# A change to a kernel

A Trainium2 kernel in raw Bass. Each change is traced through the code before it is run; then its result is given, and at the end why.

## The inputs

From the reference program:

~~~python
kernel_name = 'mk_decoder_postln_d2_seqx_r4_038e91'
~~~

The reference program's inputs, by name, type and shape:

~~~text
x: float32 [32, 256, 256]
ctx_1024: float32 [32, 77, 256]
mask_BxS2_ik0: int32 [32, 77]
L0_attn_Wq: float32 [256, 256]
L0_attn_bq: float32 [256]
L0_attn_Wk: float32 [256, 256]
L0_attn_bk: float32 [256]
L0_attn_Wv: float32 [256, 256]
L0_attn_bv: float32 [256]
L0_attn_Wo: float32 [256, 256]
L0_attn_bo: float32 [256]
L0_xattn_w_q: float32 [256, 256]
L0_xattn_w_kv: float32 [256, 512]
L0_xattn_w_proj: float32 [256, 256]
L0_xattn_b_proj: float32 [256]
L0_xattn_g_x: float32 [256]
L0_xattn_b_x: float32 [256]
L0_xattn_g_kv: float32 [256]
L0_xattn_b_kv: float32 [256]
L0_ffn_attn_mask: bool [1024, 1024]
L0_ffn_Wg: float32 [256, 16]
L0_ffn_Wq: float32 [16, 256, 64]
L0_ffn_bq: float32 [16, 64]
L0_ffn_Wkv: float32 [16, 256, 128]
L0_ffn_bkv: float32 [16, 128]
L0_ffn_Wo: float32 [16, 64, 256]
L0_ffn_bo: float32 [256]
L0_ffn_ln_g: float32 [256]
L0_ffn_ln_b: float32 [256]
L1_attn_g: float32 [256]
L1_attn_W_in: float32 [1024, 256]
L1_attn_W_out: float32 [256, 512]
L1_attn_conv_w: float32 [512, 4]
L1_attn_conv_b: float32 [512]
L1_attn_W_x: float32 [33, 512]
L1_attn_W_dt: float32 [512, 1]
L1_attn_b_dt: float32 [512]
L1_attn_A_log: float32 [512, 16]
L1_attn_D: float32 [512]
L1_xattn_Wq: float32 [256, 256]
L1_xattn_bq: float32 [256]
L1_xattn_Wk: float32 [256, 256]
L1_xattn_bk: float32 [256]
L1_xattn_Wv: float32 [256, 256]
L1_xattn_bv: float32 [256]
L1_xattn_Wo: float32 [256, 256]
L1_xattn_bo: float32 [256]
L1_ffn_w_gate: float32 [1024, 256]
L1_ffn_w_up: float32 [1024, 256]
L1_ffn_w_down: float32 [256, 1024]
~~~

## The kernel

This version passes the check below. Parts that the changes do not touch are left out, as marked.

~~~python
import concourse.bass as bass
from concourse import mybir
from contextlib import ExitStack
fp32 = mybir.dt.float32
bf16 = mybir.dt.bfloat16
i32 = mybir.dt.int32
ALU = mybir.AluOpType
ACT = mybir.ActivationFunctionType
AX = mybir.AxisListType
P = 128
B = 32
S = 256
D = 256
T = S // P
C = D // P
H = 16
# ... lines 17 to 29 left out
    def sb(self, name, shape, dt=fp32):
        return self.ctx.enter_context(self.nc.sbuf_tensor(f"{self.name}_{name}", shape, dt))
    def ps(self, name, shape, dt=fp32):
        return self.ctx.enter_context(self.nc.psum_tensor(f"{self.name}_{name}", shape, dt))
    def sem(self, name):
        return self.nc.alloc_semaphore(name=f"{self.name}_{name}")
# ... lines 36 to 39 left out
        self.eng, self.sem, self.per_turn, self.done, self.turn = eng, sem, per_turn, 0, None
# ... lines 41 to 60 left out
def in_turns(eng, step, turns, per, around, link=None):
# ... lines 62 to 87 left out
        link(v.scalar_tensor_tensor(out=rest[:, :] if k == 1 else out[:, :], in0=parts[:, k, :],
                                    scalar=pick[:, k:k + 1], in1=rest[:, :], op0=ALU.mult, op1=ALU.add))
class FeedForwardWeights:
    def __init__(self, st, wgu_d, wd_d, ident_d):
        self.I = I = wd_d.shape[0]
        self.ident = st.sb("ident", [P, P])
# ... lines 94 to 105 left out
def linear_attention(nc, x_in, x_out, wqT, bq, wkvT, bkv, woT, bo, ident_d, blocks_d):
    PER = 4
    def at_least(eng, sem_, n):
        if type(n) is not int or n > 0:
            eng.wait_ge(sem_, n)
    def number(j, b):
        return PER * j + b
    with Stage(nc, "la") as st:
        sb, ps, sem = st.sb, st.ps, st.sem
        ident = sb("ident", [P, P])
# ... lines 116 to 122 left out
        minus_half = sb("minus_half", [P, T])
# ... lines 124 to 137 left out
        stats = sb("stats", [P, 2, T, 6])
        mv = sb("mv", [P, 2, T, 2])
        veps = sb("veps", [P, 2, T])
        rstd = sb("rstd", [P, 2, T])
# ... lines 142 to 156 left out
        oT_made, oT_copied, biased = sem("oT_made"), sem("oT_copied"), sem("biased")
        proj_made, res_added = sem("proj_made"), sem("res_added")
        var_ready, rstd_ready, y_ready = sem("var_ready"), sem("rstd_ready"), sem("y_ready")
# ... lines 160 to 287 left out
        def _(pool):
            def add_bias(j, b):
                pool.wait_ge(xT_made, number(j, b) + 1)
                pool.tensor_tensor(x[:, b], x[:, b], bo_r[:, :].unsqueeze(1).broadcast_to([P, T, D]), ALU.add).then_inc(biased, 1)
            def root(j, b):
# ... lines 293 to 295 left out
                pool.tensor_tensor(rstd[:, p], veps[:, p], minus_half[:, :], ALU.pow).then_inc(rstd_ready, 1)
# ... lines 297 to 307 left out
        def _(dve):
# ... lines 309 to 312 left out
            def residual(j, b):
                p = b % 2
                dve.wait_ge(proj_made, number(j, b) + 1)
                dve.wait_ge(biased, number(j, b) + 1)
                dve.tensor_tensor(r[:, p], pY[:, :, :], x[:, b], ALU.add).then_inc(res_added, 1)
                dve.wait_ge(res_added, number(j, b) + 1)
# ... lines 319 to 325 left out
            def finish(j, b):
                p = b % 2
                dve.wait_ge(rstd_ready, number(j, b) + 1)
                dve.wait_ge(y_stored[p], 32 * j + 16 * (b // 2 + 1))
                for t in range(T):
                    last = dve.tensor_scalar(y[:, p, t, :], r[:, p, t, :], mv[:, p, t, 0:1], rstd[:, p, t:t + 1],
                                             ALU.subtract, ALU.mult)
                last.then_inc(y_ready, 1)
# ... lines 334 to 363 left out
def cross_attention(nc, name, x_in, x_out, ctx_d, wq_d, wkv_d, wo_d, bo_d, ident_d, heads_d,
# ... lines 365 to 373 left out
    with Stage(nc, name) as st:
        sb, ps, sem = st.sb, st.ps, st.sem
        ident = sb("ident", [P, P])
# ... lines 377 to 397 left out
        minus_half = sb("minus_half", [P, 3])
        minus_one = sb("minus_one", [P, 3])
# ... lines 400 to 428 left out
        stats = sb("stats", [P, 2, T, 6])
        mv = sb("mv", [P, 2, T, 2])
        veps = sb("veps", [P, 2, T])
        neg = sb("neg", [P, 2, T])
        rstd = sb("rstd", [P, 2, T])
        shift = sb("shift", [P, 2, T])
# ... lines 435 to 453 left out
        oT_made, oT_ready, proj_made, res_added = sem("oT_made"), sem("oT_ready"), sem("proj_made"), sem("res_added")
        var_ready, rstd_ready, y_ready = sem("var_ready"), sem("rstd_ready"), sem("y_ready")
# ... lines 456 to 469 left out
        def batches(eng, batch, link=None):
# ... lines 471 to 477 left out
        def _(sp):
# ... lines 479 to 488 left out
            def spread_v(n, meanwhile=None):
# ... lines 490 to 493 left out
                for i, (lo, hi) in enumerate(pieces):
                    if meanwhile is not None and i == 8:
                        sp.wait_ge(res_added, meanwhile)
# ... lines 497 to 527 left out
        def _(pe):
# ... lines 529 to 561 left out
            def project_q(j, b, two_before):
                if two_before is not None:
                    pe.wait_ge(res_added, number(*two_before) + 1)
# ... lines 565 to 612 left out
            def project_out(j, b, ahead):
                pe.wait_ge(oT_ready, 2 * number(j, b) + 2)
                if ahead is not None:
                    pe.wait_ge(q_copied, number(*ahead) + 1)
                for t in range(T):
                    for c in range(C):
                        last = pe.matmul(pG[0][:, t * D:(t + 1) * D], oT[:, b % 2, c, t * P:(t + 1) * P], wo[:, c, :],
                                         start=(c == 0), stop=(c == C - 1))
                last.then_inc(proj_made, 1)
            def batch(this, nxt, after, before, two_before, three_before):
# ... lines 623 to 638 left out
                if before is not None:
                    if nxt is None:
                        pe.wait_ge(res_added, number(*two_before) + 1)
# ... lines 642 to 664 left out
            pe.wait_ge(res_added, B - 1)
            project_out(*last_batch, None)
        @block.scalar
        def _(act):
# ... lines 669 to 751 left out
            def finish(j, b):
                p = b % 2
                act.wait_ge(rstd_ready, number(j, b) + 1)
                act.wait_ge(y_stored[p], 32 * j + 16 * (b // 2 + 1))
                for t in range(T):
                    last = act.activation(y[:, p, t, :], r[:, p, t, :], ACT.Identity, bias=shift[:, p, t:t + 1], scale=rstd[:, p, t:t + 1])
                last.then_inc(y_ready, 1)
# ... lines 759 to 783 left out
        def _(pool):
# ... lines 785 to 791 left out
            def divide(j, b, u):
# ... lines 793 to 796 left out
                pool.tensor_tensor(prob[:, u % 2, 0:HC * CTX].rearrange("p (h s) -> p h s", h=HC), e[:, u % 2].rearrange("p (h s) -> p h s", h=HC),
                                   rec_head[:, u, :].unsqueeze(2).broadcast_to([P, HC, CTX]), ALU.mult).then_inc(p_ready, 1)
# ... lines 799 to 808 left out
            def add_bias(j, b):
                pool.wait_ge(n_ready if normed else xT_made, number(j, b) + 1)
                pool.tensor_tensor(x[:, b], x[:, b], bo[:, :].unsqueeze(1).broadcast_to([P, T, D]), ALU.add).then_inc(bias_added, 1)
# ... lines 812 to 824 left out
            def rstd_of(j, b):
# ... lines 826 to 830 left out
                pool.tensor_tensor(shift[:, p], neg[:, p], rstd[:, p], ALU.mult).then_inc(rstd_ready, 1)
# ... lines 832 to 849 left out
        def _(dve):
# ... lines 851 to 865 left out
            def unit(j, b, u):
# ... lines 867 to 870 left out
                dve.tensor_tensor(low[:, u % 2].rearrange("p (g h s) -> p g h s", g=4, h=2), s,
                                  m.unsqueeze(3).broadcast_to([P, 4, 2, CTX]), ALU.subtract).then_inc(low_ready, 1)
# ... lines 873 to 894 left out
            def residual(j, b):
# ... lines 896 to 901 left out
                dve.sem_inc(res_added, 1)
# ... lines 903 to 940 left out
def cross_attention_in_halves(nc, name, x_in, x_out, ctx_d, wq_d, wkv_d, wo_d, bo_d, ident_d, heads_d,
# ... lines 942 to 951 left out
    with Stage(nc, name) as st:
        sb, ps, sem = st.sb, st.ps, st.sem
        ident = sb("ident", [P, P])
# ... lines 955 to 975 left out
        minus_half = sb("minus_half", [P, 3])
        minus_one = sb("minus_one", [P, 3])
# ... lines 978 to 1006 left out
        stats = sb("stats", [P, 2, T, 6])
        mv = sb("mv", [P, 2, T, 2])
        veps = sb("veps", [P, 2, T])
        neg = sb("neg", [P, 2, T])
        rstd = sb("rstd", [P, 2, T])
        shift = sb("shift", [P, 2, T])
# ... lines 1013 to 1032 left out
        oT_made, oT_ready, proj_made, res_added = sem("oT_made"), sem("oT_ready"), sem("proj_made"), sem("res_added")
        var_ready, rstd_ready, y_ready = sem("var_ready"), sem("rstd_ready"), sem("y_ready")
# ... lines 1035 to 1048 left out
        def batches(eng, batch, link=None):
# ... lines 1050 to 1056 left out
        def _(sp):
# ... lines 1058 to 1067 left out
            def spread_v(n, meanwhile=None):
# ... lines 1069 to 1072 left out
                for i, (lo, hi) in enumerate(pieces):
                    if meanwhile is not None and i == 8:
                        sp.wait_ge(res_added, meanwhile)
# ... lines 1076 to 1108 left out
        def _(pe):
# ... lines 1110 to 1142 left out
            def project_q(j, b, two_before):
                if two_before is not None:
                    pe.wait_ge(res_added, number(*two_before) + 1)
# ... lines 1146 to 1193 left out
            def project_out(j, b, ahead):
                pe.wait_ge(oT_ready, 2 * number(j, b) + 2)
                if ahead is not None:
                    pe.wait_ge(q_copied, number(*ahead) + 1)
                for t in range(T):
                    for c in range(C):
                        last = pe.matmul(pG[0][:, t * D:(t + 1) * D], oT[:, b % 2, c, t * P:(t + 1) * P], wo[:, c, :],
                                         start=(c == 0), stop=(c == C - 1))
                last.then_inc(proj_made, 1)
            def batch(this, nxt, after, before, two_before, three_before):
# ... lines 1204 to 1219 left out
                if before is not None:
                    if nxt is None:
                        pe.wait_ge(res_added, number(*two_before) + 1)
# ... lines 1223 to 1246 left out
            pe.wait_ge(res_added, B - 1)
            project_out(*last_batch, None)
        @block.scalar
        def _(act):
# ... lines 1251 to 1333 left out
            def finish(j, b):
                p = b % 2
                act.wait_ge(rstd_ready, number(j, b) + 1)
                act.wait_ge(y_stored[p], 32 * j + 16 * (b // 2 + 1))
                for t in range(T):
                    last = act.activation(y[:, p, t, :], r[:, p, t, :], ACT.Identity, bias=shift[:, p, t:t + 1], scale=rstd[:, p, t:t + 1])
                last.then_inc(y_ready, 1)
# ... lines 1341 to 1366 left out
        def _(pool):
# ... lines 1368 to 1374 left out
            def divide(j, b, u):
# ... lines 1376 to 1379 left out
                pool.tensor_tensor(prob[:, u % 2, 0:HC * CTX].rearrange("p (h s) -> p h s", h=HC), e[:, u % 2].rearrange("p (h s) -> p h s", h=HC),
                                   rec_head[:, u, :].unsqueeze(2).broadcast_to([P, HC, CTX]), ALU.mult).then_inc(p_ready, 1)
# ... lines 1382 to 1391 left out
            def add_bias(j, b):
                pool.wait_ge(n_ready if normed else xT_made, number(j, b) + 1)
                pool.tensor_tensor(x[:, b], x[:, b], bo[:, :].unsqueeze(1).broadcast_to([P, T, D]), ALU.add).then_inc(bias_added, 1)
# ... lines 1395 to 1407 left out
            def rstd_of(j, b):
# ... lines 1409 to 1413 left out
                pool.tensor_tensor(shift[:, p], neg[:, p], rstd[:, p], ALU.mult).then_inc(rstd_ready, 1)
# ... lines 1415 to 1432 left out
        def _(dve):
# ... lines 1434 to 1448 left out
            def unit(j, b, u):
# ... lines 1450 to 1453 left out
                dve.tensor_tensor(low[:, u % 2].rearrange("p (g h s) -> p g h s", g=4, h=2), s,
                                  m.unsqueeze(3).broadcast_to([P, 4, 2, CTX]), ALU.subtract).then_inc(low_ready, 1)
# ... lines 1456 to 1483 left out
            def residual(j, b):
# ... lines 1485 to 1490 left out
                dve.sem_inc(res_added, 1)
# ... lines 1492 to 1531 left out
def expert_attention(nc, x_in, x_out, wg_d, wq_d, wkv_d, wo_d, bqkv_d, bo_d, ln_d, ident_d, iota_d, posmask_d,
                     sum4_d, pick4_d):
    E, F, SP, G8, NG = H, 64, 4, 8, 8
    NT = NG * G8
    NU = NT // 2
# ... lines 1537 to 1541 left out
    def at_least(eng, sem_, n):
        if n > 0:
            eng.wait_ge(sem_, n)
    with Stage(nc, "ea") as outer:
        ident = outer.sb("ident", [P, P])
# ... lines 1547 to 1558 left out
        ln_gb = outer.sb("ln_gb", [P, 2, D])
# ... lines 1560 to 1577 left out
        with Stage(nc, "route") as st:
# ... lines 1579 to 1602 left out
            x_loaded = [sem(f"x_loaded{g}") for g in range(NG)]
# ... lines 1604 to 1740 left out
        with Stage(nc, "expert") as st:
# ... lines 1742 to 1758 left out
            out_made, out_copied, chain = sem("out_made"), sem("out_copied"), sem("chain")
# ... lines 1760 to 1764 left out
            def _(sp):
                for e in range(WS, E):
                    sp.wait_ge(out_made, e - WS + 1)
                    load_expert(sp, e)
            @block.tensor
            def _(pe):
# ... lines 1771 to 1790 left out
                def spread(e):
                    pe.wait_ge(prob_ready, e + 1)
                    at_least(pe, av_ready, e)
# ... lines 1794 to 1797 left out
                def output(e):
                    pe.wait_ge(av_ready, e + 1)
                    at_least(pe, out_copied, e)
# ... lines 1801 to 1804 left out
                    last.then_inc(out_made, 1)
# ... lines 1806 to 1824 left out
            def _(act):
# ... lines 1826 to 1828 left out
                def values(e):
                    act.wait_ge(v_made, e + 1)
                    at_least(act, av_ready, e - 1)
# ... lines 1832 to 1836 left out
                def output(e):
                    act.wait_ge(out_made, e + 1)
# ... lines 1839 to 1855 left out
            def _(dve):
# ... lines 1857 to 1859 left out
                def products(e):
                    dve.wait_ge(q_ready, e + 1)
                    dve.wait_ge(k_ready, e + 1)
                    dve.tensor_tensor(prod[:, e % 2], q_sb[:, e % 2, :].unsqueeze(1).broadcast_to([P, 2, S]), k_sb[:, e % 2],
# ... lines 1864 to 1891 left out
        with Stage(nc, "scatter") as st:
            sb, ps, sem = st.sb, st.ps, st.sem
            R = 3
            BUNDLES = NU + 3
            slots = sb("slots", [P, 2, 2, C * 2 * E, SP])
            turned = sb("turned", [P, 2, 2, C + 1, P])
# ... lines 1898 to 1903 stand in the diff
            stats = sb("stats", [P, 2, 2, 6])
            mv = sb("mv", [P, 2, 4, 2])
            veps = sb("veps", [P, 2, 4])
            rstd = sb("rstd", [P, 2, 4])
            shift = sb("shift", [P, 2, 4])
            pt = [ps(f"pt{k}", [P, C + 1, P]) for k in range(4)]
            py = [ps(f"py{k}", [P, 2, D]) for k in range(2)]
# ... lines 1911 to 1917 stand in the diff
            def pair_tiles(k):
                return x[:, 2 * k:2 * k + 2, :]
            @block.sync
            def _(sp):
                for g in range(NG):
# ... lines 1923 to 1925 left out
                sp.wait_ge(y_stored, 16 * SP * NG)
            @block.tensor
            def _(pe):
                def turn(k):
                    p = k % 2
                    pe.wait_ge(slots_ready, k + 1)
                    at_least(pe, turn_copied, k - 1)
# ... lines 1933 to 1939 left out
                def scatter(k):
                    p = k % 2
                    pe.wait_ge(turn_copied, k + 1)
                    at_least(pe, res_added, k - 1)
# ... lines 1944 to 1949 left out
                for k in range(NU):
                    scatter(k)
                    if k + 2 < NU:
                        turn(k + 2)
            @block.scalar
            def _(act):
# ... lines 1956 to 1964 left out
                def normalise(out, src, n, which, ready):
                    for t in range(2):
                        at = 2 * which + t
                        last = act.activation(out[:, t, :], src[:, t, :], ACT.Identity, bias=shift[:, n % 2, at:at + 1],
                                              scale=rstd[:, n % 2, at:at + 1])
# ... lines 1970 to 1975 left out
                for k in range(BUNDLES + 1):
                    if k + 3 < NU:
                        stage(k + 3)
                    if k + 2 < NU:
                        copy(k + 2)
                    if k >= 1:
                        n = k - 1
                        act.wait_ge(shift_ready, n + 1)
                        if n < NU:
                            normalise(z[:, n % 2], r[:, n % R], n, 0, z_ready)
                        if n >= 3:
                            normalise(pair_tiles(n - 3), r2[:, (n - 3) % R], n, 1, y_ready)
            @block.gpsimd
# ... lines 1989 to 2011 stand in the diff
                    for t in range(2):
                        last = dve.bn_stats(stats[:, which, t, :], src[:, t, :])
                    link(last)
                    dve.memset(spacer[:, :], 0.0)
                    for t in range(2):
                        last = dve.bn_aggr(mv[:, n % 2, 2 * which + t, :], stats[:, which, t, :])
                    return last
                def first(k):
                    dve.wait_ge(y_made, k + 1)
                    at_least(dve, z_ready, k - R + 1)
                    dve.tensor_tensor(r[:, k % R], py[k % 2][:, :, :], pair_tiles(k), ALU.add).then_inc(res_added, 1)
                def second(k):
                    dve.wait_ge(scaled, k + 1)
                    dve.wait_ge(biased, k + 1)
                    at_least(dve, y_ready, k - R + 1)
                    dve.tensor_tensor(r2[:, k % R], z[:, k % 2], pair_tiles(k), ALU.add).then_inc(r2_added, 1)
                link = Chain(dve, chain, 0)
                link(dve.memset(mv[:, :, :, :], 1.0))
                for k in range(BUNDLES + 1):
                    if k < NU:
                        first(k)
                    if 3 <= k < BUNDLES:
                        second(k - 3)
# ... lines 2035 to 2045 stand in the diff
                    if k < BUNDLES:
                        last.then_inc(var_ready, 1)
def mamba(nc, x_in, x_out, ct_dram, g_d, win_d, wout_d, conv_d, wx_d, dtp_d, alog_d, ident_d):
    DI = wout_d.shape[0]
    IC = DI // P
    N = alog_d.shape[2]
    GB = 2
    NG = B // GB
    TT = GB * T
    GS = GB * S
    K = N * IC
# ... lines 2057 to 2059 left out
    with Stage(nc, "ma") as st:
        sb, ps, sem = st.sb, st.ps, st.sem
        ident = sb("ident", [P, P])
        twice = sb("twice", [P, P])
# ... lines 2064 to 2066 left out
        wout = sb("wout", [P, IC, D])
# ... lines 2068 to 2075 left out
        minus_half = sb("minus_half", [P, TT])
        spacer = sb("spacer", [P, 1])
        x = sb("x", [P, TT, D])
        xr = sb("xr", [P, TT, D])
# ... lines 2080 to 2099 left out
        gT = sb("gT", [P, TT, DI])
        ln1 = gT
        yv = one_av
        stats = sb("stats", [P, TT, 6])
        mv = sb("mv", [P, TT, 2])
        veps = sb("veps", [P, TT])
        rstd = sb("rstd", [P, TT])
        y = sb("y", [P, TT, D])
        py = ps("py", [P, TT, DI])
        pbu = [ps(f"pbu{k}", [P, GS]) for k in range(2)]
        pm = [ps(f"pm{k}", [P, GS]) for k in range(2)]
        first_loaded, win_loaded, late_loaded, x_loaded, xr_loaded, y_stored = sem("first_loaded"), sem("win_loaded"), sem("late_loaded"), sem("x_loaded"), sem("xr_loaded"), sem("y_stored")
# ... lines 2112 to 2123 left out
        a_ready, scanned, multiplied = sem("a_ready"), sem("scanned"), sem("multiplied")
        summed, gated, yv_made, yv_copied, out_made = sem("summed"), sem("gated"), sem("yv_made"), sem("yv_copied"), sem("out_made")
        var_ready, rstd_ready, y_ready = sem("var_ready"), sem("rstd_ready"), sem("y_ready")
        act_chain, dve_chain, pool_chain = sem("act_chain"), sem("dve_chain"), sem("pool_chain")
        block = st.block()
        first_loads = [(ident[:, :], ident_d), (A[:, :, :], alog_d), (gain[:, :], g_d)]
# ... lines 2130 to 2135 stand in the diff
        POOL_TILES = {2: 1, 3: 1, 4: 1, 5: 1, 6: 1, 9: 1, 10: 1, 11: 1}
        def tiles_until(table, s):
            return sum(n for k, n in table.items() if k <= s)
        def groups(eng, group, link=None, turns=NG // 2 - 1):
            if link:
# ... lines 2141 to 2151 left out
            for g in range(2 * turns + 1, NG):
                group(g, g % 2, False, g == NG - 1)
        @block.sync
        def _(sp):
            def load_x(g):
                sp.dma_start(x[:, :, :], xf_in[g]).then_inc(x_loaded, 16)
            def load_xr(g):
                sp.dma_start(xr[:, :, :], xf_in[g]).then_inc(xr_loaded, 16)
# ... lines 2160 to 2169 left out
            def group(g, par, first, last):
                for s in range(N):
                    if s == 1 and not last and not (type(g) is int and g + 2 >= NG):
# ... lines 2173 to 2178 left out
                    if s == 12:
                        if not first:
                            store_y(g - 1, 1)
                            sp.wait_ge(out_made, 2 * g)
                        load_xr(g)
                    sp.wait_ge(multiplied, K * g + (IC * s + 12))
# ... lines 2185 to 2201 left out
            groups(sp, group, turns=NG // 2 - 2)
            for half in range(2):
                store_y(NG - 1, half)
            sp.wait_ge(y_stored, 16 * (2 * NG + 2))
        @block.tensor
        def _(pe):
            def turn_x(n, c):
# ... lines 2209 to 2212 left out
                for t in range(TT):
                    last = pe.matmul(pm[c][:, t * P:(t + 1) * P], x[:, t, c * P:(c + 1) * P], rdiag[:, t, :],
                                     start=True, stop=True)
                last.then_inc(xT_made, 1)
            def project_x(n, f, c):
# ... lines 2218 to 2222 left out
                last = pe.matmul(pm[0][:, :], win[:, c, f * P:(f + 1) * P], xnT[:, c, :], start=(c == 0), stop=(c == C - 1))
                if c == C - 1:
                    last.then_inc(in_made, 1)
            def project_z(n, t, c, first):
# ... lines 2227 to 2233 left out
                last = pe.matmul(pm[1][:, :], xnT[:, c, t * P:(t + 1) * P], win[:, c, DI:2 * DI], start=(c == 0), stop=(c == C - 1))
                if c == C - 1:
                    last.then_inc(z_made, 1)
            def parameters(n, par, c):
                if c == 0:
                    pe.wait_ge(silu_done, n + 1)
                last = pe.matmul(pm[0][0:2 * N + 1, :], wx[:, c, :], xc[:, par, c, :], start=(c == 0), stop=(c == IC - 1))
                if c == IC - 1:
                    last.then_inc(ct_made, 1)
            def spread_l(n):
                pe.wait_ge(ct_copied, n + 1)
                pe.matmul(pm[0][:, :], ones[:, :], ct[0:1, :], start=True, stop=True).then_inc(l_made, 1)
# ... lines 2246 to 2250 left out
            def turn_u(n, c):
# ... lines 2252 to 2256 left out
                for t in range(TT):
                    last = pe.transpose(pm[0][:, t * P:(t + 1) * P], u[:, c, t * P:(t + 1) * P], ident[:, :])
                last.then_inc(uT_made, 1)
            def turn_state(g, s, c):
# ... lines 2261 to 2266 left out
                pe.wait_ge(scanned, K * g + (IC * s + c + 7))
                for t in range(TT):
                    last = pe.transpose(pbu[c % 2][:, t * P:(t + 1) * P], bu[:, s % 2, t, c * P:(c + 1) * P], ident[:, :])
                last.then_inc(bu_turned, 1)
            def sum_state(g, s, c):
                if s == 0 and c == 0:
                    pe.wait_ge(gated, TT * g + TT)
                pe.wait_ge(multiplied, K * g + (IC * s + c + 9))
# ... lines 2275 to 2282 left out
            def turn_gated(g, t, prep):
                if t == 0:
                    pe.wait_ge(gated, TT * g + 2 * TT)
                    if prep:
                        pe.wait_ge(xT_copied, 2 * g + 6)
                    elif prep is False:
                        pe.wait_ge(z_copied, TT * g + 2 * TT)
                else:
                    pe.wait_ge(yv_copied, TT * g + t)
                for c in range(IC):
                    last = pe.transpose(pm[1][:, c * P:(c + 1) * P], gT[:, t, c * P:(c + 1) * P], ident[:, :])
                last.then_inc(yv_made, 1)
            def project_out(g, t, piece):
                if t == 0 and piece == 0:
                    pe.wait_ge(yv_copied, TT * g + TT)
                    pe.wait_ge(xr_loaded, 16 * g + 16)
                if t == 2 and piece == 0:
                    pe.wait_ge(y_ready, 2 * g + 1)
                out = pm[1][:, (t % 2) * D:(t % 2 + 1) * D]
                if piece == 0:
                    pe.matmul(out, twice[:, :], xr[:, t, :], start=True, stop=False)
                for c in (2 * piece, 2 * piece + 1):
                    last = pe.matmul(out, yv[:, c, t * P:(t + 1) * P], wout[:, c, :], start=False, stop=(c == IC - 1))
                if t % 2 == 1 and piece == 1:
                    last.then_inc(out_made, 1)
# ... lines 2308 to 2314 left out
            def group(g, par, first, last):
                n, prep = g + 1, not last
                done = 0
                for s in range(N):
                    for c in range(IC):
                        turn_state(g, s, c)
                        at = IC * s + c
                        if at < LAG and not first:
                            late = K - LAG + at
# ... lines 2324 to 2333 left out
                        if (s, c) in GATED and not first:
                            turn_gated(g - 1, GATED[s, c], prep)
                        if (s, c) in OUT and not first:
                            project_out(g - 1, *OUT[s, c])
# ... lines 2338 to 2365 left out
            spread_l(0)
            turn_b(0)
            for c in range(IC):
                turn_u(0, c)
            groups(pe, group)
# ... lines 2371 to 2381 stand in the diff
            def copy_z(n, par, t, src=pm[1]):
                if t == 0 and not (type(n) is int and n < 2):
                    act.wait_ge(gated, TT * n)
                act.wait_ge(z_made, TT * n + (t + 1))
                act.activation(sz[:, par, t, :], src[:, :], ACT.Copy).then_inc(z_copied, 1)
# ... lines 2387 to 2390 left out
            def copy_xT(n, c):
                act.wait_ge(xT_made, 2 * n + (c + 1))
                act.activation(xnT[:, c, :], pm[c][:, :], ACT.Copy, scale=gain[:, c:c + 1]).then_inc(xT_copied, 1)
            def first_tap(n, par, f, src=pm[0]):
# ... lines 2395 to 2402 left out
            def copy_parameters(n):
                act.wait_ge(ct_made, n + 1)
                act.wait_ge(ct_stored, 16 * n + 16)
                act.activation(ct[0:2 * N + 1, :], pm[0][0:2 * N + 1, :], ACT.Copy).then_inc(ct_copied, 1)
            def copy_b(n, par):
                act.wait_ge(b_made, n + 1)
                act.activation(b_t[:, par], pm[0][:, :].rearrange("p (t k) -> p t k", t=TT)[:, :, 1:N + 1], ACT.Copy).then_inc(b_copied, 1)
            def step_size(n, par, half):
# ... lines 2411 to 2414 left out
                for c in (2 * half, 2 * half + 1):
                    act.activation(dt[:, par, c, :], pm[0][:, :], ACT.Relu, bias=dtp[:, 1, c:c + 1], scale=dtp[:, 0, c:c + 1])
                    last = act.activation(av[:, c, :], pm[0][:, :], ACT.Abs, bias=dtp[:, 1, c:c + 1], scale=dtp[:, 0, c:c + 1])
# ... lines 2418 to 2421 left out
            def step_log(n, half):
                act.wait_ge(one_ready, 2 * n + (half + 1))
                act.activation(ln1[:, 2 * half:2 * half + 2, :], one_av[:, 2 * half:2 * half + 2, :], ACT.Ln).then_inc(ln_ready, 1)
            def copy_uT(n, par, c):
# ... lines 2426 to 2434 stand in the diff
                    act.wait_ge(uT_copied, IC * g + IC)
                    act.wait_ge(b_copied, g + 1)
                act.wait_ge(bu_turned, K * g + (IC * s + 4))
                for t in range(TT - DVE_TILES.get(s, 0) - POOL_TILES.get(s, 0)):
                    last = act.activation(bu[:, s % 2, t, :], uT[:, par, t, :], ACT.Copy, scale=b_t[:, par, t, s:s + 1])
                last.then_inc(bu_ready, 1)
            def decay(g, par, s):
                for c in range(IC):
                    if s == 0:
                        act.wait_ge(dt_ready, IC * g + (c + 1))
                    act.wait_ge(scanned, K * g + (IC * s + c + 1))
# ... lines 2446 to 2449 left out
            def group(g, par, first, last):
                n, prep, np_ = g + 1, not last, 1 - par
                ahead = not (type(g) is int and g + 2 >= NG)
                for s in range(N):
# ... lines 2454 to 2462 left out
                    if s in (3, 4) and not first:
                        copy_gated(g - 1, 2 * s - 5)
# ... lines 2465 to 2484 left out
                    if s in (2, 3) and not first:
                        copy_gated(g - 1, 2 * (s - 2))
# ... lines 2487 to 2525 left out
                step_log(0, half)
            squares(1, range(TT))
            for c in range(IC):
                copy_uT(0, 0, c)
# ... lines 2530 to 2536 stand in the diff
            def rms_of(n):
                pool.wait_ge(ssq_ready, TT * n + TT)
                link(pool.tensor_tensor(ms[:, :], ssq[:, :], eps6[:, :], ALU.add))
                link.mark(pool.tensor_tensor(rms[:, :], ms[:, :], minus_half[:, :], ALU.pow))
            def rms_diagonal(n):
# ... lines 2542 to 2544 left out
                pool.tensor_tensor(rdiag[:, :, :], ident[:, :].unsqueeze(1).broadcast_to([P, TT, P]),
                                   rms[:, :].unsqueeze(2).broadcast_to([P, TT, P]), ALU.mult).then_inc(rdiag_ready, 1)
            def times_c(g, s, c):
                pool.wait_ge(scanned, K * g + (IC * s + c + 9))
                if c == 0:
                    pool.wait_ge(c_loaded[s % 4], (4 * 16) * g + 16 * (s // 4 + 1))
                pool.wait_ge(summed, K * g + (IC * s + c + 1))
                pool.tensor_tensor(ch[:, s % 2, c], h[:, s % 2, c], crep[:, s % 4, :], ALU.mult).then_inc(multiplied, 1)
            def scale_tile(g, par, s):
                pool.wait_ge(uT_copied, IC * g + IC)
                pool.wait_ge(b_copied, g + 1)
                pool.wait_ge(bu_turned, K * g + (IC * s + 4))
                t = TT - 1 - DVE_TILES.get(s, 0)
                pool.tensor_tensor(bu[:, s % 2, t, :], uT[:, par, t, :],
                                   b_t[:, par, t, s:s + 1].broadcast_to([P, DI]), ALU.mult).then_inc(pool_tile_ready, 1)
# ... lines 2560 to 2562 left out
            def rstd_of(g, half):
                k = slice(2 * half, 2 * half + 2)
                pool.wait_ge(var_ready, 2 * g + (half + 1))
                link(pool.tensor_tensor(veps[:, k], mv[:, k, 1], eps5[:, k], ALU.add))
                pool.tensor_tensor(rstd[:, k], veps[:, k], minus_half[:, k], ALU.pow).then_inc(rstd_ready, 1)
            INPUTS = {(11, 1): 0, (11, 3): 1, (12, 1): 2, (12, 3): 3}
            def group(g, par, first, last):
                n, prep = g + 1, not last
                ahead = not (type(g) is int and g + 2 >= NG)
# ... lines 2572 to 2587 left out
            link(pool.memset(minus_half[:, :], -0.5))
# ... lines 2589 to 2597 left out
            groups(pool, group, link, turns=NG // 2 - 2)
            for half in range(2):
                rstd_of(NG - 1, half)
        @block.vector
        def _(dve):
            link = Chain(dve, dve_chain, 2 * (2 + 2 * IC + 2))
            def convolve(n, par, f, k, bank=pm[0]):
                out = xc[:, par, f, :].rearrange("p (b t) -> p b t", b=GB)
                src = bank[:, :].rearrange("p (b t) -> p b t", b=GB)
# ... lines 2607 to 2633 left out
            def scan(g, s, c):
                dve.wait_ge(multiplied, K * g + (IC * s + c + 1))
                dve.wait_ge(a_ready, K * g + (IC * s + c + 1))
                dve.wait_ge(bu_turned, K * g + (IC * s + c + 9))
                dve.tensor_tensor_scan(out=h[:, s % 2, c, :], data0=a[:, s % 2, c, :], data1=pbu[c % 2][:, :],
                                       initial=0.0, op0=ALU.mult, op1=ALU.add).then_inc(scanned, 1)
            def scale_tile(g, par, s, k):
# ... lines 2641 to 2643 left out
                dve.wait_ge(bu_turned, K * g + (IC * s + 4))
                t = TT - 1 - k
                dve.tensor_scalar(bu[:, s % 2, t, :], uT[:, par, t, :], b_t[:, par, t, s:s + 1], None,
                                  ALU.mult).then_inc(dve_tile_ready, 1)
            def gate(g, par, t):
                if t == 0:
# ... lines 2650 to 2659 stand in the diff
                link.wait()
                dve.memset(spacer[:, :], 0.0)
# ... lines 2662 to 2672 stand in the diff
            STATS = {(5, 2): 0, (5, 3): 1, (10, 0): 2, (10, 1): 3}
            INPUTS = {(13, 0): 0, (13, 1): 1, (13, 3): 2, (14, 0): 3}
            FINISH = {(7, 0): 0, (7, 1): 1, (11, 2): 2, (11, 3): 3}
            def group(g, par, first, last):
                n, prep, ahead = g + 1, not last, not (type(g) is int and g + 2 >= NG)
                for s in range(N):
                    for c in range(IC):
# ... lines 2680 to 2685 left out
                        if not first and (s, c) in STATS:
                            y_stats(g - 1, STATS[s, c])
                        if not first and (s, c) in ((6, 0), (10, 2)):
                            y_var(g - 1, 0 if s == 6 else 1)
                        if not first and (s, c) in FINISH:
                            finish(g - 1, FINISH[s, c])
# ... lines 2692 to 2707 left out
            dve.tensor_scalar(twice[:, :], ident[:, :], 2.0, None, ALU.mult)
# ... lines 2709 to 2716 left out
            dve.sem_inc(scanned, 8)
            dve.sem_inc(gated, TT)
# ... lines 2719 to 2727 left out
            for c in range(IC):
                step_input(0, 0, c)
            groups(dve, group, link, turns=NG // 2 - 2)
            for t in range(TT):
# ... lines 2732 to 2741 stand in the diff
    IC = I // P
    ROUND = 12582912.0
    FLOOR = 1e-5
    NT = 2 * B
    XB = 8
    BT = 2 * XB
    with Stage(nc, "ff") as st:
        sb, ps, sem = st.sb, st.ps, st.sem
# ... lines 2750 to 2756 left out
        minus_half = sb("minus_half", [P, 1])
# ... lines 2758 to 2764 left out
        xr = sb("xr", [P, T, D])
# ... lines 2766 to 2776 left out
        stats = sb("stats", [P, 4, 6])
        mv = sb("mv", [P, 4, 2])
        veps = sb("veps", [P, 4])
        rstd = sb("rstd", [P, 4])
# ... lines 2781 to 2798 left out
        def tiles(eng, slot, link=None):
# ... lines 2800 to 2945 left out
        def _(pool):
            def factors_x(tile):
                m = tile[1] // 2
                pool.wait_ge(xs_ready, batch_count(tile))
                pool.tensor_tensor(fgu[:, m % 4], xunit[:, m % 4, :].unsqueeze(2).broadcast_to([P, T, 2]),
                                   wmean[:, 0:2].unsqueeze(1).broadcast_to([P, T, 2]), ALU.mult).then_inc(fgu_ready, 1)
# ... lines 2952 to 2959 left out
            def finish(tile):
                j, k = tile
                q, b = k % 4, k // 2
                pool.wait_ge(var_ready, count(tile))
                if k % 2 == 0:
                    pool.wait_ge(y_stored[b % 2], 16 * (XB // 2) * j + 16 * (b // 2 + 1))
                link(pool.tensor_tensor(veps[:, q:q + 1], mv[:, q, 1:2], eps[:, :], ALU.add))
                link(pool.tensor_tensor(rstd[:, q:q + 1], veps[:, q:q + 1], minus_half[:, :], ALU.pow))
                pool.tensor_tensor(pool_spacer[:, :], eps[:, :], eps[:, :], ALU.add)
                pool.tensor_scalar(y[:, b % 2, k % 2, :], r[:, q, :], mv[:, q, 0:1], rstd[:, q:q + 1],
                                   ALU.subtract, ALU.mult).then_inc(y_ready, 1)
# ... lines 2971 to 2987 left out
        def _(dve):
# ... lines 2989 to 3007 left out
            def moments(tile):
# ... lines 3009 to 3012 left out
                dve.bn_aggr(mv[:, q, :], stats[:, q, :]).then_inc(var_ready, 1)
# ... lines 3014 to 3119 left out
~~~

## The check

Each version is built for the chip and then run in the instruction-level simulator with its race detector on. The run must end, and the outputs must be finite and agree with the reference within bounds. A version can fail by a data race, a semaphore race, a deadlock, NaN or inf, wrong values, a read of memory that it has not written, or a refusal by the build. The simulator fills memory that was never written with NaN and refuses most reads of bytes that still belong to an earlier tile.

## Change 1, to the kernel above

~~~diff
--- before.py
+++ after.py
@@ -1898,6 +1898,8 @@
             spacer = sb("spacer", [P, 1])
             eps = sb("eps", [P, 4])
             minus_half = sb("minus_half", [P, 4])
+            minus_one = sb("minus_one", [P, 4])
+            neg = sb("neg", [P, 2, 4])
             r = sb("r", [P, R, 2, D])
             z = sb("z", [P, 2, 2, D])
             r2 = sb("r2", [P, R, 2, D])
@@ -1911,7 +1913,7 @@
             y_stored = sem("y_stored")
             slots_ready, turn_made, turn_copied, y_made = sem("slots_ready"), sem("turn_made"), sem("turn_copied"), sem("y_made")
             res_added, biased, var_ready = sem("res_added"), sem("biased"), sem("var_ready")
-            rstd_ready, shift_ready = sem("rstd_ready"), sem("shift_ready")
+            shift_ready = sem("shift_ready")
             z_ready, scaled, r2_added, y_ready = sem("z_ready"), sem("scaled"), sem("r2_added"), sem("y_ready")
             chain, pool_chain = sem("chain"), sem("pool_chain")
             block = st.block()
@@ -1989,23 +1991,22 @@
             def _(pool):
                 link = Chain(pool, pool_chain, 0)
                 pool.memset(eps[:, :], LN_EPS)
+                pool.memset(minus_one[:, :], -1.0)
                 link(pool.memset(minus_half[:, :], -0.5))
                 for k in range(BUNDLES + 1):
                     if k >= 1:
                         n = k - 1
                         pool.wait_ge(var_ready, n + 1)
                         at_least(pool, y_ready, n - 4)
+                        pool.tensor_tensor(neg[:, n % 2, :], mv[:, n % 2, :, 0], minus_one[:, :], ALU.mult)
                         link(pool.tensor_tensor(veps[:, n % 2, :], mv[:, n % 2, :, 1], eps[:, :], ALU.add))
-                        pool.tensor_tensor(rstd[:, n % 2, :], veps[:, n % 2, :], minus_half[:, :], ALU.pow).then_inc(rstd_ready, 1)
+                        link(pool.tensor_tensor(rstd[:, n % 2, :], veps[:, n % 2, :], minus_half[:, :], ALU.pow))
+                        pool.tensor_tensor(shift[:, n % 2, :], neg[:, n % 2, :], rstd[:, n % 2, :], ALU.mult).then_inc(shift_ready, 1)
                     if 2 <= k < NU + 2:
                         n = k - 2
                         pool.wait_ge(z_ready, n + 1)
                         pool.tensor_tensor(z[:, n % 2], z[:, n % 2], ln_gb[:, 0, :].unsqueeze(1).broadcast_to([P, 2, D]),
                                            ALU.mult).then_inc(scaled, 1)
-                    if k < NU:
-                        pool.wait_ge(res_added, k + 1)
-                        pool.tensor_tensor(pair_tiles(k), pair_tiles(k), ln_gb[:, 1, :].unsqueeze(1).broadcast_to([P, 2, D]),
-                                           ALU.add).then_inc(biased, 1)
             @block.vector
             def _(dve):
                 def moments(src, n, which):
@@ -2035,11 +2036,8 @@
                     if k < NU:
                         dve.wait_ge(res_added, k + 1)
                         last = moments(r[:, k % R], k, 0)
-                    if k >= 1:
-                        n = k - 1
-                        dve.wait_ge(rstd_ready, n + 1)
-                        dve.scalar_tensor_tensor(out=shift[:, n % 2, :], in0=mv[:, n % 2, :, 0], scalar=-1.0,
-                                                 in1=rstd[:, n % 2, :], op0=ALU.mult, op1=ALU.mult).then_inc(shift_ready, 1)
+                        dve.tensor_tensor(pair_tiles(k), pair_tiles(k), ln_gb[:, 1, :].unsqueeze(1).broadcast_to([P, 2, D]),
+                                          ALU.add).then_inc(biased, 1)
                     if 3 <= k < BUNDLES:
                         dve.wait_ge(r2_added, k - 2)
                         last = moments(r2[:, (k - 3) % R], k, 1)
@@ -2130,6 +2128,8 @@
         late_loads = [(conv[:, :, :], conv_d), (dtp[:, :, :], dtp_d),
                       (wx_cols[:, :, :], wx_d.rearrange("(c p) f -> p c f", p=P)),
                       (wout[:, :, :], wout_d.rearrange("(c p) f -> p c f", p=P))]
+        last_turns = [pm[1], pm[0], pbu[0], pbu[1]]
+        last_outs = [pm[1], pm[0]]
         first_x = [pm[0], pbu[0], pbu[1], py[:, 0, :]]
         first_z = [pm[1], py[:, 1, :], py[:, 2, :], py[:, 3, :]]
         DVE_TILES = {1: 1, 7: 2, 8: 1, 9: 1, 10: 1, 15: 1}
@@ -2371,11 +2371,21 @@
             for late in range(K - LAG, K):
                 sum_state(NG - 1, late // IC, late % IC)
             pe.wait_ge(y_ready, 2 * NG - 2)
+            pe.wait_ge(scanned, K * NG + 8)
+            pe.wait_ge(gated, TT * NG + TT)
             for t in range(TT):
-                turn_gated(NG - 1, t, None)
+                for c in range(IC):
+                    last = pe.transpose(last_turns[t][:, c * P:(c + 1) * P], gT[:, t, c * P:(c + 1) * P], ident[:, :])
+                last.then_inc(yv_made, 1)
+            pe.wait_ge(yv_copied, TT * NG)
+            pe.wait_ge(xr_loaded, 16 * NG)
             for t in range(TT):
-                for piece in range(2):
-                    project_out(NG - 1, t, piece)
+                out = last_outs[t // 2][:, (t % 2) * D:(t % 2 + 1) * D]
+                pe.matmul(out, twice[:, :], xr[:, t, :], start=True, stop=False)
+                for c in range(IC):
+                    last = pe.matmul(out, yv[:, c, t * P:(t + 1) * P], wout[:, c, :], start=False, stop=(c == IC - 1))
+                if t % 2 == 1:
+                    last.then_inc(out_made, 1)
         @block.scalar
         def _(act):
             link = Chain(act, act_chain, 0)
@@ -2426,9 +2436,9 @@
                 act.wait_ge(uT_made, IC * n + (c + 1))
                 act.activation(uT[:, par, :, c * P:(c + 1) * P], pm[0][:, :].rearrange("p (t d) -> p t d", t=TT),
                                ACT.Copy).then_inc(uT_copied, 1)
-            def copy_gated(g, t):
+            def copy_gated(g, t, bank=pm[1]):
                 act.wait_ge(yv_made, TT * g + (t + 1))
-                act.activation(yv[:, :, t * P:(t + 1) * P], pm[1][:, :].rearrange("p (c t) -> p c t", c=IC),
+                act.activation(yv[:, :, t * P:(t + 1) * P], bank[:, :].rearrange("p (c t) -> p c t", c=IC),
                                ACT.Copy).then_inc(yv_copied, 1)
             def scale_b(g, par, s):
                 if s == 0:
@@ -2530,7 +2540,7 @@
             scale_b(0, 0, 0)
             groups(act, group, turns=NG // 2 - 2)
             for t in range(TT):
-                copy_gated(NG - 1, t)
+                copy_gated(NG - 1, t, last_turns[t])
         @block.gpsimd
         def _(pool):
             link = Chain(pool, pool_chain, 2 * (2 + 2))
@@ -2650,10 +2660,10 @@
                     dve.wait_ge(sz_ready, g + 1)
                     dve.wait_ge(summed, K * g + (K + 8))
                 dve.tensor_tensor(gT[:, t, :], py[:, t, :], sz[:, par, t, :], ALU.mult).then_inc(gated, 1)
-            def y_stats(g, t):
+            def y_stats(g, t, bank=pm[1]):
                 if t % 2 == 0:
                     dve.wait_ge(out_made, 2 * g + (t // 2 + 1))
-                last = dve.bn_stats(stats[:, t, :], pm[1][:, (t % 2) * D:(t % 2 + 1) * D])
+                last = dve.bn_stats(stats[:, t, :], bank[:, (t % 2) * D:(t % 2 + 1) * D])
                 if t % 2 == 1:
                     link.mark(last)
             def y_var(g, half):
@@ -2662,11 +2672,11 @@
                 for t in (2 * half, 2 * half + 1):
                     last = dve.bn_aggr(mv[:, t, :], stats[:, t, :])
                 last.then_inc(var_ready, 1)
-            def finish(g, t):
+            def finish(g, t, bank=pm[1]):
                 if t % 2 == 0:
                     dve.wait_ge(rstd_ready, 2 * g + (t // 2 + 1))
                     dve.wait_ge(y_stored, 32 * g + 16 * (t // 2 + 1))
-                last = dve.tensor_scalar(y[:, t, :], pm[1][:, (t % 2) * D:(t % 2 + 1) * D], mv[:, t, 0:1], rstd[:, t:t + 1],
+                last = dve.tensor_scalar(y[:, t, :], bank[:, (t % 2) * D:(t % 2 + 1) * D], mv[:, t, 0:1], rstd[:, t:t + 1],
                                          ALU.subtract, ALU.mult)
                 if t % 2 == 1:
                     last.then_inc(y_ready, 1)
@@ -2732,10 +2742,10 @@
                 gate(NG - 1, (NG - 1) % 2, t)
             for half in range(2):
                 for t in (2 * half, 2 * half + 1):
-                    y_stats(NG - 1, t)
+                    y_stats(NG - 1, t, last_outs[half])
                 y_var(NG - 1, half)
                 for t in (2 * half, 2 * half + 1):
-                    finish(NG - 1, t)
+                    finish(NG - 1, t, last_outs[half])
 def bit_ffn(nc, x_in, x_out, weights_ahead):
     ident, wgu_f, wd_f, wsum, I = (weights_ahead.ident, weights_ahead.wgu_f, weights_ahead.wd_f, weights_ahead.wsum,
                                    weights_ahead.I)
~~~

### Trace

1. The hunks in order.
- Scatter stage: new SBUF tiles `minus_one` [P, 4] and `neg` [P, 2, 4].
- Semaphore `rstd_ready` is dropped from the scatter stage.
- Pool: memset of `minus_one`. Pool now writes `neg`, `veps`, `rstd` and `shift` and increments `shift_ready`. The bias add on `pair_tiles(k)` leaves pool together with its wait on `res_added`.
- DVE: the `shift` computation and its wait on `rstd_ready` go. The bias add with `biased` arrives.
- Mamba: lists `last_turns` and `last_outs` of PSUM tiles.
- PE epilogue: four added waits, transposes into four tiles, matmuls into `pm[1]` and `pm[0]`. The waits inside `turn_gated` and `project_out` go.
- `copy_gated`, `y_stats` and `finish` take a `bank`. The ACT and DVE epilogues pass it.

2. Constants. NT = 64, NU = 32, BUNDLES = 35, so k runs 0 to 35. For mamba NG = 16, TT = 4, GS = 512. `K - LAG` and the offsets such as `IC * s + 4` fit IC = 4. Each `pm` and `pbu` tile is [P, 512] fp32, one bank.

3. Pool chain, read after write. Is `neg` complete before `shift` reads it? `neg` is issued before the linked `veps` add, and the linked `rstd` follows. The body of `Chain` is left out. Its use as `link(...)` followed by a dependent instruction shows a mark and a wait. All four instructions use the same partitions on the same cores, and two linked waits stand between the `neg` write and its read. `minus_one` is set before the linked memset of `minus_half`, so that link covers it. The operands are SBUF fp32 of shape [P, 4], legal on GpSimd.

4. `mv` slot reuse. DVE writes `mv[:, k % 2]` through `bn_aggr` in `moments(..., k, 0)` at trip k. Pool reads the same slot for bundle k − 2 in `neg` (column 0) and `veps` (column 1), at pool trip k − 1. In the old code DVE at trip k − 1 ran `dve.wait_ge(rstd_ready, n + 1)` with n = k − 2. That wait placed pool's read of slot (k − 2) % 2 before DVE's trip k. The wait is removed. Does another DVE wait replace it?

5. DVE waits up to the `bn_aggr` of trip k, apart from its own `link(last)` in `moments`:
- `first(k)` waits `y_made ≥ k+1` and `z_ready ≥ k − 2`.
- `second(k − 3)`, for 3 ≤ k < 35, waits `scaled ≥ k − 2`, `biased ≥ k − 2`, `y_ready ≥ k − 5`.
- `res_added ≥ k + 1` is DVE's own count.

`scaled` reaches k − 2 when pool scales `z` of bundle k − 3. That happens at pool trip k − 1 under `if 2 <= k < NU + 2: n = k - 2`. In that same pool trip the block `if k >= 1: n = k - 1` comes first and handles bundle k − 2, with linked waits after `veps` and `rstd`. For k = 10, DVE waits `scaled ≥ 8`, given at pool trip 9, after `neg` and `veps` of bundle 8 in slot 0. The last case, k = 34, waits `scaled ≥ 32`, given at pool trip 33 after bundle 32. For 3 ≤ k ≤ 34 the wait on `scaled` closes the question.

6. The first trips. Trips 0 and 1 write slots 0 and 1 for the first time after the memset of `mv`. Trip 2 writes slot 0 again, and `second` does not run because `3 <= k` is false. `first(2)` calls `at_least(dve, z_ready, 2 - 3 + 1)`, which is 0, and `at_least` waits only `if n > 0`. So DVE trip 2 waits on `y_made ≥ 3`, its own `res_added ≥ 3` and its own chain alone.

7. Does `y_made ≥ 3` carry an order from pool? `scatter(2)` waits `turn_copied ≥ 3` and `res_added ≥ 1`. ACT runs `copy(k + 2)` at trip k = 0, which is `copy(2)`, and at trip 0 ACT does not reach `act.wait_ge(shift_ready, n + 1)`. `turn(2)` waits `slots_ready ≥ 3` and `turn_copied ≥ 1`. `stage(3)` falls at ACT trip 0, so `stage(2)` comes earlier still. The bodies of `stage` and `copy` are left out. They run before any wait on `shift_ready`, and the printed pool code has no increment from its first read of `mv` up to `shift_ready` other than the chain semaphore, which is pool's own. No path from pool's bundle 0 reaches DVE trip 2. The `bn_aggr` into `mv[:, 0, 0:2, :]` at trip 2 is unordered against pool's reads `mv[:, 0, :, 0]` and `mv[:, 0, :, 1]` for n = 0. The two accesses overlap in rows 0 and 1 of slot 0.

8. `shift` and `rstd` reuse. Pool at bundle n overwrites slot n % 2, which ACT read for bundle n − 2. `y_ready ≥ n − 4` is given by the second `normalise` of bundle n − 2, once n ≥ 5. For n = 2, 3, 4, pool's previous trip waited `z_ready ≥ n − 1`, the count of the first `normalise` of bundle n − 2. For n = 34, `y_ready ≥ 30` matches bundle 32. Both tiles are covered.

9. Bias add on DVE. It follows `dve.wait_ge(res_added, k + 1)`, so `first(k)` has finished reading `pair_tiles(k)`. `second(k)` waits `biased ≥ k + 1` before its read. The count reaches 32 over k = 0 to 31. ACT's later write of `pair_tiles(n − 3)` waits on `shift_ready` of bundle n, which follows `var_ready` after `second(n − 3)`. This move is sound.

10. Mamba semaphore values. `scanned` starts at 8 by `dve.sem_inc(scanned, 8)` and gains K per group, so `K * NG + 8` is reached and frees `pbu[0]` and `pbu[1]`. `gated` starts at TT and ends at 4 × 16 + 4 = 68, equal to the old `TT * g + 2 * TT` at g = 15. `yv_copied ≥ 64` and `xr_loaded ≥ 256` equal the old waits at g = 15. None of these can hang.

11. Mamba banks. ACT reads `last_turns[t]` after `yv_made ≥ 60 + t + 1`, while PE writes a different bank. All four copies finish before the matmuls by `yv_copied ≥ 64`. The removed wait `y_ready ≥ 2g + 1` guarded reuse of `pm[1]`, and tiles 2 and 3 now go to `pm[0]`, which DVE reads only after `out_made ≥ 32`. Within a bank, tile t finishes accumulating before tile t + 1 issues `start=True`. The Trainium skill, PSUM — Partial Sum Buffer, states that this flag clears written-bits and leaves data in place, so the sums stand. The last readers of `pm[0]` before the epilogue are called in lines left out. Those are preparation steps for a next group, gated by `prep = not last`.

12. Weighing. The mamba changes and the bias move close on printed waits. The removal of the `rstd_ready` wait is covered by `scaled` from trip 3 on, but at trip 2 nothing orders DVE's write of `mv[:, 0]` against pool's read for bundle 0. The missing order exists on every schedule and does not depend on timing. The values may come out right when pool is quick, yet the race detector is expected to report a write after read on `mv` in the scatter stage.

Verdict before the run: it fails with a data race (chance of passing: 10 in 100).

### Result

The version failed with a data race.

~~~text
RaceCondition: Single-core race (core 0)
WRITE(scatter_mv) without proper synchronization with prior op READ(scatter_mv) which is Pool instruction #622, but this WRITE is only synchronized with Pool instructions through #618.
Prior Instruction I-8696 :  PL TensorTensor wait:S[scatter_var_ready]>=1 out=[dt.float32@scatter_neg_set:[[8, 128], [1, 4]]] in=[dt.float32@scatter_mv_set:[[16, 128], [2, 4]], dt.float32@scatter_minus_one_set:[[4, 128], [1, 4]]] op=AluOpType.mult 
Current Instruction I-9065 : DVE BNStatsAggregate out=[dt.float32@scatter_mv_set:[[16, 128], [1, 2]]] in=[dt.float32@scatter_stats_set:[[24, 128], [1, 6]]] 
~~~

## Trying a fix

Step 7 found it: DVE's scatter_mv write at trip 2 passes Pool #622, ordered only through #618. DVE needs shift_ready at k - 1. Same slip: shift_ready(n) no longer follows second(n - 2), so ACT may overwrite that z slot; it needs r2_added at n - 1.

~~~diff
--- before.py
+++ after.py
@@ -1985,4 +1985,5 @@
                         act.wait_ge(shift_ready, n + 1)
                         if n < NU:
+                            at_least(act, r2_added, n - 1)
                             normalise(z[:, n % 2], r[:, n % R], n, 0, z_ready)
                         if n >= 3:
@@ -2036,4 +2037,5 @@
                     if k < NU:
                         dve.wait_ge(res_added, k + 1)
+                        at_least(dve, shift_ready, k - 1)
                         last = moments(r[:, k % R], k, 0)
                         dve.tensor_tensor(pair_tiles(k), pair_tiles(k), ln_gb[:, 1, :].unsqueeze(1).broadcast_to([P, 2, D]),
~~~

At trip 2, shift_ready of 1 places both pool reads of slot 0 before bn_aggr. For z, second(n - 2) runs at DVE trip n + 1 and needs only scaled n - 1, z_ready n - 1, y_ready n - 4 and earlier scatters, so the ACT wait closes no cycle. Counts stay below 32. The mamba epilogue, never reached by the first run's report, is the remaining risk, mainly through left-out readers of pm[0]. Chance of passing: 86 in 100.

The patched version passed the check.

The patched version passed, which confirms the missing order on `mv`; it was not run on a chip. No run shows that the race on `z` fires, since the patch added both waits at once. It cures the fault. The DVE wait adds order at trip 2 only: from trip 3 on, `second(k - 3)` waits for `scaled` k - 2, and pool gives that count after `shift_ready` k - 1. The forecast's "needs only" is false: `second` also waits `dve.wait_ge(biased, k + 1)`, and DVE at trip n waits for `shift_ready` n - 1.

## Why change 1 failed

The Trainium skill, Trainium Architecture — The Big Picture, gives the rule: engines run in parallel and are ordered only through semaphores. Before the change, `dve.wait_ge(rstd_ready, n + 1)` at trip 1 protected the first reuse of `mv`, and the DVE `shift`, behind `second(n - 2)` in program order, protected `z`. A chip is exposed too: a late pool would take bundle 2's statistics for bundle 0.

The trace in hindsight. Steps 4, 6 and 7 decided it. Step 12 overstates one point: the mamba changes do not close on printed waits alone, since step 11 left the last readers of `pm[0]` to left-out lines. Its weighing also passes over `z`, which steps 4 to 8 did not examine when they followed the tiles that lost the DVE `shift`. The order between ACT's write of `z[:, n % 2]` and the read in `second(n - 2)` rested on that instruction.

Step 2 took IC = 4 from the offsets; the printed copy of a 512-column bank, split with `c=IC`, into P columns of `yv` bears it out. Steps 3, 7 and 11 rested on left-out lines: `Chain`, `stage` and `copy`, the last readers of `pm[0]`. The message bears out step 7. The patched version keeps the pool chain and the mamba epilogue, and its pass settles steps 3 and 11 for the simulator only.

To carry over. When an instruction moves to another engine and a semaphore wait goes with it, list every slot reuse that the wait, or the moved instruction's place in program order, also ordered, and test the replacement at the first reuse, where guards such as `3 <= k` or `if n > 0` skip the other waits.
